# A change to a kernel

A Trainium2 kernel in raw Bass. Each change is traced through the code before it is run; then its result is given, and at the end why.

## The inputs

From the reference program:

~~~python
kernel_name = 'mk_gnn_preln_d2_gnn_r16_3212a0'
~~~

The reference program's inputs, by name, type and shape:

~~~text
x: float32 [6250, 16]
src: int32 [206250]
dst: int32 [206250]
edge_attr_16: float32 [206250, 16]
edge_type_230: int32 [206250]
L0_gnn_rel_weight: float32 [230, 16, 16]
L0_gnn_loop_weight: float32 [16, 16]
L0_gnn_rel_emb: float32 [230, 16]
L1_gnn_W_msg: float32 [16, 256]
L1_gnn_b_msg: float32 [256]
L1_gnn_W_attn: float32 [16, 256]
L1_gnn_b_attn: float32 [256]
~~~

## The kernel

This version passes the check below. Parts that the changes do not touch are left out, as marked.

~~~python
from contextlib import ExitStack
import concourse.bass as bass
from concourse import mybir
F32 = mybir.dt.float32
BF16 = mybir.dt.bfloat16
I32 = mybir.dt.int32
I16 = mybir.dt.int16
U32 = mybir.dt.uint32
ALU = mybir.AluOpType
ACT = mybir.ActivationFunctionType
AX = mybir.AxisListType
ds = bass.ds
N, D, E, R = 6250, 16, 206250, 230
PN = 125
C = N // PN
GP = 128
GC = -(-N // GP)
LASTP = N - (GC - 1) * GP
IO = D * D
BLK = 6
NBW = 8
S = BLK * NBW
MINB = 3
HALF = BLK // 2
NHW, MINH = 2 * NBW, 2 * MINB
NV = 128
# ... lines 27 to 29 left out
NW = 9 * WCH
KE = 6 * D + 4
HI, MID, LO = 0, 3 * D, 5 * D
# ... lines 33 to 35 left out
ROW = 110
NROW = E // ROW
# ... lines 38 to 43 stand in the diff
EPS = 1e-6
MIN_NORM = 1e-10
# ... lines 46 to 52 stand in the diff
            return ctx.enter_context(nc.sbuf_tensor(name, shape, dt))
        def sem(name):
            return ctx.enter_context(nc.semaphore(name))
        arena = sb("arena", [128, 2 * S * IO])
        def at(off, n, p=PN, dt=F32):
            v = arena[0:p, off:off + n]
            return v if dt is F32 else v.bitcast(dt)
# ... lines 60 to 70 left out
        src_sb = at(17300, EPP, dt=I32)
        htan6 = at(18960, C * KT // 2).bitcast(BF16).rearrange("p (c j k) -> p c j k", j=6, k=D + 1)
        winint, winpos = at(o, WCH, GC, I32), at(o + WCH, WCH, GC)
# ... lines 74 to 79 stand in the diff
            return at(o + NROW + (C + 1) * ROW + i * C * D, GC * D, GP).rearrange("p (c d) -> p c d", d=D)
# ... lines 81 to 87 stand in the diff
        tabtmp = stage[0:1, 4608:4608 + NW // 2].bitcast(I16)
        wraw, wres = stage[0:D + 1, 11100:11100 + 2 * IO], stage[0:D + 1, 11612:11612 + 2 * IO]
# ... lines 90 to 97 left out
        sl = work[0:GP, S * D:S * D + 6 * S].rearrange("p (j s) -> p j s", s=S)
        macc = work[0:GP, 0:BLK * IO].rearrange("p (s c) -> p s c", c=IO)
# ... lines 100 to 116 stand in the diff
        h2 = gtmp(4)
        lamsum = sb("lamsum", [GP, GC + 1])
        tabs = sb("tabs", [128, NW], I16)
        ident = sb("ident", [128, 128])
        identb = sb("identb", [128, 128], BF16)
        tri = sb("tri", [PN, PN])
        ones = sb("ones", [GP, GP])
# ... lines 124 to 130 stand in the diff
        iotaf = sb("iotaf", [GP, NV])
        firsts = sb("firsts", [PN, RPP])
        cnt = sb("cnt", [PN, C + 1])
        rowi = sb("rowi", [PN, C + 1], I32)
        start0 = sb("start0", [PN, C + 1])
        key = sb("key", [PN, C])
# ... lines 137 to 142 stand in the diff
        nrm = sb("nrm", [GP, 8, C])
        bstf = sb("bstf", [GP, 2])
        bst = sb("bst", [GP, 2], I32)
        rem = sb("rem", [GP, 2])
        keep = sb("keep", [GP, 2])
        keepbig = sb("keepbig", [GP, 2])
        blkidx = sb("blkidx", [GP, 2, S], I32)
# ... lines 150 to 161 stand in the diff
        psW = ctx.enter_context(nc.psum_tensor("psW", [128, 2, 1024], F32))
        psS = ctx.enter_context(nc.psum_tensor("psS", [128, 512], F32))
# ... lines 164 to 176 stand in the diff
        tgath, hgath = (m["tg0"], m["tg1"]), (m["hg0"], m["hg1"])
        block = ctx.enter_context(nc.Block())
        def bc(v, n):
            return v.unsqueeze(len(v.shape)).to_broadcast(list(v.shape) + [n])
# ... lines 181 to 183 left out
        def window(eng, k):
            v = eng.value_load(tabgn[:, ds(k, 1)], min_val=0, max_val=GC * NHW + NHW - 1)
            return v // NHW, v % NHW + 1
# ... lines 187 to 189 left out
        def _(sp):
            sp.dma_start(rec[:, :, 0:D], x.rearrange("(p c) d -> p c d", p=PN)).then_inc(m["x_in"], 16)
            sp.dma_start(dst_sb, dst.rearrange("(p e) -> p e", p=PN)).then_inc(m["dst_in"], 16)
            sp.wait_ge(m["wzero"], 1)
            sp.dma_start(relW[0:D, 0:RO].rearrange("i (r o) -> i r o", o=D), relw.rearrange("r i o -> i r o")).then_inc(m["relw_in"], 16)
            sp.dma_start(relW[D:D + 1, 0:RO], relemb.rearrange("(a r) o -> a (r o)", a=1)).then_inc(m["relw_in"], 16)
# ... lines 196 to 202 stand in the diff
            sp.wait_ge(m["rsplit"], 1)
            for j, part in enumerate((0, 1, 2, 0, 1, 0)):
                sp.dma_start(relW6[j * (D + 1):(j + 1) * (D + 1), :], rparts[:, part, :]).then_inc(m["relw6_in"], 16)
# ... lines 206 to 213 stand in the diff
                    sp.wait_ge(m["tbl_sb"], t * 8 + (4 * j + 4 + 2))
# ... lines 215 to 230 stand in the diff
            pool.memset(tri[:], 1.0).then_inc(m["init"], 1)
# ... lines 232 to 238 left out
            pool.wait_ge(m["firsts_ready"], 1)
            pool.dma_start(first_d.rearrange("(p c) -> p c", p=PN), firsts[:]).then_inc(m["firsts_dram"], 16)
# ... lines 241 to 243 left out
            for c in range(C + 1):
                pool.indirect_dma_start(out=dstblk[:, c, :], out_offset=None, in_=dst.rearrange("(r w) -> r w", w=ROW),
                                        in_offset=bass.IndirectOffsetOnAxis(ap=rowi[:, c:c + 1].bitcast(U32), axis=0)).then_inc(m["rows_in"], 16)
# ... lines 247 to 249 left out
            for c in range(C):
                pool.indirect_dma_start(out=info_d, out_offset=bass.IndirectOffsetOnAxis(ap=ranki[:, c:c + 1].bitcast(U32), axis=0),
                                        in_=rec[:, c, :], in_offset=None).then_inc(m["info_dram"], 16)
# ... lines 253 to 255 left out
            for a in (0, full // 2):
                pool.dma_start(info[:, a:a + full // 2, :],
                               info_d[a * GP:(a + full // 2) * GP, :].rearrange("(g p) w -> p g w", p=GP)).then_inc(m["info_in"], 16)
            pool.dma_start(info[0:LASTP, full, :], info_d[full * GP:N, :]).then_inc(m["info_in"], 16)
            pool.wait_ge(m["win_ready"], 16)
            pairs = pool.value_load(npair[0:1, 0:1], min_val=(GC + 1) // 2, max_val=NW // 2 - 2)
# ... lines 262 to 268 stand in the diff
            def pair_block(w, q):
                pool.wait_ge(m["bst_ready"], w + 1)
                pool.sem_inc(m["passed"], 1)
                pool.indirect_dma_start(out=blkidx[:, q, :], out_offset=None, in_=pairp_d.rearrange("(e a) -> e a", a=1),
                                        in_offset=bass.IndirectOffsetOnAxis(ap=bst[:, q:q + 1].bitcast(U32), axis=0)).then_inc(m["blk_in"], 16)
            def gather(rows, idx, q, b, n, done):
                for s in range(b * n, (b + 1) * n):
                    pool.indirect_dma_start(out=gath[:, q, s, :], out_offset=None, in_=rows,
                                            in_offset=bass.IndirectOffsetOnAxis(ap=idx[:, q, s:s + 1].bitcast(U32), axis=0)).then_inc(done[q], 16)
            pair_block(0, 0)
            with pool.Fori(0, pairs) as i:
                for q in range(2):
                    k = 2 * i + q
                    _, nh = window(pool, k)
                    pool.wait_ge(m["blk_in"], 16 * k + 16)
                    pool.wait_ge(m["l0_math"], k + 1)
                    pool.sem_inc(m["passed"], 1)
                    for b in range(MINH):
                        gather(table_d, blkidx, q, b, HALF, tgath)
                    if q:
                        pool.wait_ge(tgath[0], pool.snap(cum[0]) * (16 * HALF))
                        pool.sem_inc(m["passed"], 1)
                    else:
                        with pool.If(i > 0):
                            pool.wait_ge(tgath[1], pool.snap(cum[1]) * (16 * HALF))
                            pool.sem_inc(m["passed"], 1)
                    pair_block(k + 1, 1 - q)
                    for b in range(MINH, NHW):
                        with pool.If(nh > b):
                            gather(table_d, blkidx, q, b, HALF, tgath)
                    pool.reg_add(cum[q], cum[q], nh)
# ... lines 300 to 327 stand in the diff
                w = pool.snap(sent)
                pool.wait_ge(m["fin"], w + 1)
                pool.sem_inc(m["passed"], 1)
                with pool.If(w > 0):
                    pool.wait_ge(m["out_done"], w * 16)
                    pool.sem_inc(m["passed"], 1)
# ... lines 334 to 360 stand in the diff
        @block.tensor
        def _(pe):
# ... lines 363 to 389 left out
            nc.tensor.matmul(psS[0:PN, NV:2 * NV], tri[:], ncls, start=True, stop=True).then_inc(m["cls_ps"], 1)
# ... lines 391 to 397 left out
            pairs, nstep = steps(pe)
# ... lines 399 to 406 left out
            cumb, nhp = pe.alloc_register("cumBp"), pe.alloc_register("nhPrev")
# ... lines 408 to 414 stand in the diff
                    for j in range(8):
                        last = nc.tensor.transpose(psTb[0:KE, t % 3, j, 0:GP], efs[:, 8 * t + j, :], identb[0:GP, 0:GP])
                    last.then_inc(m["efT_ps"], 1)
# ... lines 418 to 423 left out
            def exp_sums(q, h):
                for s in range(h * HALF, (h + 1) * HALF):
                    nc.tensor.matmul(psS[0:GP, 0:IO], ident[0:GP, 0:GP], score[:, q, s, :], start=False, stop=False)
            def prod_sums(h):
# ... lines 428 to 434 stand in the diff
                for q in range(2):
                    k = 2 * i + q
                    _, nh = window(pe, k)
                    nb = blocks(nh)
                    tb, prev = pe.snap(cumb), pe.snap(nhp)
                    pe.wait_ge(m["efT_sb"], k * (S // 8) + (S // 8 + 3))
                    for h in range(NHW):
# ... lines 442 to 445 left out
                                weights(0, q, h, tb * 4)
# ... lines 447 to 457 stand in the diff
                            if h < MINH:
# ... lines 459 to 471 left out
            prev = pe.snap(nhp)
# ... lines 473 to 479 stand in the diff
            nc.scalar.activation(nrm[0:PN, 1, :], nrm[0:PN, 0, :], ACT.Sqrt).then_inc(m["std_ready"], 1)
# ... lines 481 to 483 left out
            nc.scalar.copy(rparts[:, 0, :], relW).then_inc(m["rhi_done"], 1)
            act.wait_ge(m["rres_done"], 1)
            nc.scalar.copy(rparts[:, 1, :], relW).then_inc(m["rmid_done"], 1)
# ... lines 487 to 494 left out
                        act.sem_inc(m["passed"], 1)
# ... lines 496 to 510 left out
            pairs = act.value_load(npair[0:1, 0:1], min_val=(GC + 1) // 2, max_val=NW // 2 - 2)
            with act.Fori(0, pairs) as i:
                for q in range(2):
# ... lines 514 to 517 left out
                    nc.scalar.activation(sl[:, 3, :], sl[:, 2, :], ACT.Tanh, scale=SQC).then_inc(m["th_ready"], 1)
# ... lines 519 to 522 left out
            act.wait_ge(m["hnorm"], 3)
# ... lines 524 to 552 stand in the diff
                        nc.scalar.activation(v, v, ACT.Exp).then_inc(m["exp_done"], 1)
                    with act.If(nh % 2 > 0):
                        act.wait_ge(m["sub_done"], tb + nb)
                        v = score[:, q, ds((nh - 1) // 2 * BLK, HALF), :]
                        nc.scalar.activation(v, v, ACT.Exp).then_inc(m["exp_done"], 1)
                    act.reg_add(cumb, cumb, nb)
        @block.vector
# ... lines 560 to 566 stand in the diff
            V.memset(urow[:, 0:IO], -BIG)
# ... lines 568 to 582 left out
            def tt(o, a, b, op):
                V.tensor_tensor(o, a, b, op)
                V.drain()
            def ts(o, a, s1, s2, op0, op1=None):
                if op1 is None:
                    V.tensor_scalar(o, a, s1, None, op0)
                else:
                    V.tensor_scalar(o, a, s1, s2, op0, op1)
                V.drain()
# ... lines 592 to 604 left out
            V.tensor_copy(firsts[:], dst_sb.rearrange("p (r w) -> p r w", w=ROW)[:, :, 0]).then_inc(m["firsts_ready"], 1)
# ... lines 606 to 630 left out
            V.tensor_tensor(relW, relW, rparts[:, 0, :], ALU.subtract)
# ... lines 632 to 637 stand in the diff
            V.tensor_copy(nodeid[:], nodei[:])
            V.tensor_copy(iotaf[:], iotai[:])
            V.drain()
            dve.wait_ge(m["firstrow_in"], 16)
# ... lines 642 to 645 left out
            ts(cnt[:], cnt[:], -1.0, 0.0, ALU.add, ALU.max)
# ... lines 647 to 652 stand in the diff
            V.drain()
# ... lines 654 to 725 left out
            V.tensor_copy(nidx[:, 0:GC - 1], info[:, 0:GC - 1, 2 * D + 2])
# ... lines 727 to 732 stand in the diff
            ts(col[:, 5:6], col[:, 5:6], -float(GC), None, ALU.add)
# ... lines 734 to 737 left out
            pairs, nstep = steps(dve)
# ... lines 739 to 759 left out
            deg = info[:, :, 2 * D + 1]
            def window_start(w, q, done):
                g, _ = window(dve, w)
                n = tabs[0:GP, ds(w, 1)]
                V.scalar_tensor_tensor(bstf[:, q:q + 1], n, float(S), start[:, ds(g, 1)], ALU.mult, ALU.add)
                V.scalar_tensor_tensor(rem[:, q:q + 1], n, -float(S), deg[:, ds(g, 1)], ALU.mult, ALU.add)
                V.tensor_scalar(keep[:, q:q + 1], n, 1.0, None, ALU.min)
                V.drain()
                V.tensor_scalar(keepbig[:, q:q + 1], keep[:, q:q + 1], -1.0, 2.0 * BIG, ALU.add, ALU.mult)
                V.tensor_scalar(bst[:, q:q + 1], bstf[:, q:q + 1], float(E), None, ALU.min)
                V.drain().then_inc(done, 1)
# ... lines 771 to 776 stand in the diff
                    k = 2 * i + q
                    G = gath[:, q, :, :]
                    g, nh = window(dve, k)
                    dve.reg_add(cum[q], cum[q], nh)
                    V.tensor_scalar(valid[:, q, :], iotaf[:, 0:S], rem[:, q:q + 1], None, ALU.is_lt)
                    if q:
                        dve.wait_ge(m["blk_in"], 16 * k)
                        dve.sem_inc(m["passed"], 1)
# ... lines 785 to 787 left out
                            dve.sem_inc(m["passed"], 1)
# ... lines 789 to 810 left out
                    V.tensor_tensor(numer[:, ds(g, 1), :].rearrange("p a d -> p (a d)"),
# ... lines 812 to 821 stand in the diff
            V.tensor_scalar(nrm[:, 0, 0:GC], deg[:, 0:GC], 1.0, None, ALU.max).then_inc(m["hnorm"], 1)
# ... lines 823 to 863 left out
            norm_relu(h2, xnew[:, 0:GC, :], gtmp(3), nrm[:, :, 0:GC], m["hnorm"], m["hnorm_out"], 3)
# ... lines 865 to 923 stand in the diff
                        hb = gath[:, q, ds(b * BLK + HALF * s, HALF), :]
                        V.tensor_tensor(dst_ap.rearrange("p s (i o) -> p s i o", o=D),
                                        psW[0:GP, s, 0:HALF * IO].rearrange("p (s i o) -> p s i o", i=D, o=D),
                                        bc(hb, D), ALU.mult).then_inc(m["w_free"], free)
# ... lines 928 to 930 left out
                        V.drain()
# ... lines 932 to 938 stand in the diff
                    with dve.If(odd > 0):
# ... lines 940 to 962 stand in the diff
                        for s in range(halves):
# ... lines 964 to 968 left out
                        V.tensor_tensor(pr, pr, blk.rearrange("p s c -> p (s c)"), ALU.mult).then_inc(m["q_ready"], 1)
# ... lines 970 to 972 left out
                        messages(last, 1)
# ... lines 974 to 981 stand in the diff
    import numpy as _np
# ... lines 983 to 991 left out
    scratch = [nc.dram_tensor(n, s, t, kind="Internal").ap() for n, s, t in (
# ... lines 993 to 997 left out
~~~

## The check

Each version is built for the chip and then run in the instruction-level simulator with its race detector on. The run must end, and the outputs must be finite and agree with the reference within bounds. A version can fail by a data race, a semaphore race, a deadlock, NaN or inf, wrong values, a read of memory that it has not written, or a refusal by the build. The simulator fills memory that was never written with NaN and refuses most reads of bytes that still belong to an earlier tile.

## Change 1, to the kernel above

~~~diff
--- before.py
+++ after.py
@@ -38,6 +38,9 @@
 RPP = NROW // PN
 EPP = E // PN
 INFO = 2 * D + 4
+ERP = E // PN
+ECH = 50
+CHR = ERP // ECH
 BIG = 2.0 ** 120
 CURV = 0.01
 SQC = 0.1
@@ -46,7 +49,8 @@
 BALL = 1e-5
 LN_EPS = 1e-5
 def build(nc, x, src, dst, efeat, etype, relw, loopw, relemb, wmsg, bmsg, wattn, battn, out, scratch):
-    table_d, srcp_d, pairp_d, efp_d, h2_d, first_d, info_d = scratch
+    table_d, srcp_d, pairp_d, _, h2_d, first_d, info_d = scratch
+    ef6_d = nc.dram_tensor("ef6", ((E + S) * KE,), BF16, kind="Internal").ap()
     ctx = ExitStack()
     with ctx:
         def sb(name, shape, dt=F32):
@@ -74,6 +78,9 @@
         winhot, winrel = at(o + 2 * WCH, WCH, GC), at(o + 3 * WCH, WCH, GC)
         lhs = at(21200, 3 * GP, GC).rearrange("p (j n) -> p j n", j=3)
         rec = at(22700, C * INFO).rearrange("p (c w) -> p c w", w=INFO)
+        efc = at(0, 2 * CHR * D).rearrange("p (q r d) -> p q r d", q=2, d=D)
+        efres = at(2 * CHR * D, CHR * D).rearrange("p (r d) -> p r d", d=D)
+        ef6 = at(3 * CHR * D, CHR * KE).bitcast(BF16).rearrange("p (q r k) -> p q r k", q=2, k=KE)
         def tmp(i):
             return at(o + NROW + (C + 1) * ROW + i * C * D, C * D).rearrange("p (c d) -> p c d", d=D)
         def gtmp(i):
@@ -81,7 +88,8 @@
         stage = sb("stage", [128, RING * BLK * IO + S * KE // 2 + S * GP])
         prod = stage[0:GP, 0:RING * BLK * IO]
         o2 = RING * BLK * IO
-        efs = stage[0:GP, o2:o2 + S * KE // 2].bitcast(BF16).rearrange("p (s k) -> p s k", k=KE)
+        efrow = stage[0:GP, o2:o2 + S * KE // 2].bitcast(BF16)
+        efs = efrow.rearrange("p (s k) -> p s k", k=KE)
         o2 += S * KE // 2
         efT = stage[0:KE, o2:o2 + S * GP].bitcast(BF16).rearrange("k (q s n) -> k q s n", q=2, n=GP)
         tabgn = stage[127:128, o2:o2 + NW // 2].bitcast(I16)
@@ -100,17 +108,14 @@
         def col256(j, n=1):
             return work[0:GP, BLK * IO + j * IO:BLK * IO + (j + n) * IO]
         mold, ratio = col256(0), col256(1)
-        mred = ratio
-        total = col256(2, 2).rearrange("p (a c) -> p a c", a=2)
-        mnew = col256(4, 2).rearrange("p (q c) -> p q c", q=2)
-        diff = col256(6, 2).rearrange("p (q c) -> p q c", q=2)
+        total = col256(2, 2)
+        mnew, diff = col256(4), col256(5)
         cfac = col256(8, 2).rearrange("p (q c) -> p q c", q=2)
         gath = sb("gath", [GP, 2, S, D])
         efraw = sb("efraw", [GP, 2, max(S * D, EPP // 2)])
         et_sb = efraw[0:PN, :, :].rearrange("p q n -> p (q n)")[:, 0:EPP].bitcast(I32)
         pair_sb = et_sb
-        efin = efraw[:, 0, 0:S * D].rearrange("p (s d) -> p s d", d=D)
-        efres = efraw[:, 1, 0:S * D].rearrange("p (s d) -> p s d", d=D)
+        carry = efraw[:, 0, 0:2 * IO]
         wst = sb("wst", [KE, 2 * IO], BF16)
         info = sb("info", [GP, GC + 1, INFO])
         xnew = sb("xnew", [GP, GC + 1, D])
@@ -124,7 +129,7 @@
         zero = sb("zero", [1, 512], BF16)
         urow = sb("urow", [1, 2 * IO], BF16)
         pad1 = sb("pad1", [1, D])
-        padrow = gath[0:1, 0, :, :].rearrange("p s d -> p (s d)")
+        padrow = gath[0:1, :, :, :].rearrange("p q s d -> p (q s d)")
         nodei = sb("nodei", [PN, C + 1], I32)
         nodeid = sb("nodeid", [PN, C + 1])
         iotai = sb("iotai", [GP, NV], I32)
@@ -137,6 +142,7 @@
         rank = sb("rank", [PN, C])
         ranki = sb("ranki", [PN, C], I32)
         nidx = sb("nidx", [GP, GC + 1], I32)
+        nidx1 = sb("nidx1", [GP, GC + 1], I32)
         col = sb("col", [GC, 8])
         npairf = sb("npairf", [GP, 1])
         npair = sb("npair", [GP, 1], I32)
@@ -150,12 +156,16 @@
         hidx = sb("hidx", [GP, 2, S], I32)
         valid = sb("valid", [GP, 2, S])
         wv = work[0:GP, 0:2 * WCH].rearrange("p (a n) -> p a n", a=2)
-        valid2 = sb("valid2", [GP, S])
+        winst = sb("winst", [GP, 2, 2])
+        winno = sb("winno", [GP, 2])
+        evalid = sb("evalid", [GP, S], I32)
+        ebst = sb("ebst", [GP, 2], I32)
+        erem = sb("erem", [GP, 2])
+        ekeep = sb("ekeep", [GP, 2])
+        ekeepbig = sb("ekeepbig", [GP, 2])
         npad = sb("npad", [GP, 1])
         lsum = sb("lsum", [GP, 1])
         nsum = sb("nsum", [GP, D])
-        gx = sb("gx", [GP, 2, D + 1])
-        gid = sb("gid", [GP, 2], I32)
         orow = sb("orow", [GP, 2, D])
         oidx = sb("oidx", [GP, 2], I32)
         ft = sb("ft", [GP, D])
@@ -164,13 +174,13 @@
         psT = ctx.enter_context(nc.psum_tensor("psT", [128, 12, 128], F32))
         psTb = psT[:, :, :].rearrange("p a n -> p (a n)").bitcast(BF16).rearrange("p (t s n) -> p t s n", t=3, n=128)
         names = ("x_in dst_in edges_in relw_in wts_in wzero pads_ready const var_ready std_ready htan_ready hT_ps hT_sb "
-                 "tbl_ps tbl_sb tbl_out0 tbl_out1 firsts_ready firsts_dram firstrow_in rows_ready rows_in "
-                 "cls_ready cls_ps pair_ready pair_out srcp_out efp_out pad_out "
+                 "srcp_ready tbl_ps tbl_sb tbl_out0 tbl_out1 firsts_ready firsts_dram firstrow_in rows_ready rows_in "
+                 "cls_ready cls_ps pair_ready pair_out srcp_out pad_out efc_in0 efc_in1 ef6_split ef6_out0 ef6_out1 "
                  "loop_ready rhi_done rres_done rmid_done rsplit relw6_in rec_ready info_dram info_in deg_T plan_col plan_ps "
                  "win_ready win_hot win_ps "
                  "passed tab_ready wraw_in wsplit win_iota loop_n loop_t "
                  "bst_ready blk_in tg0 tg1 l0_math n2_ready th_ready hnorm hnorm_out h2_ready h2_out "
-                 "bst1_ready src_in ef_in idx_ready hi_done res_done mid_done lo_done valid_in "
+                 "keep_ready src_in ef_in valid_in mold_ready tot_done carry_done "
                  "hg0 hg1 h_free efT_ps efT_sb w_ready w_free d_ready c_ready "
                  "sub_done exp_done q_ready q_free sum_done sum_read fin out_done init").split()
         m = {n: sem("s_" + n) for n in names}
@@ -196,7 +206,6 @@
             sp.dma_start(relW[0:D, RO:RO + D], loopw).then_inc(m["relw_in"], 16)
             sp.dma_start(src_sb, src.rearrange("(p e) -> p e", p=PN)).then_inc(m["edges_in"], 16)
             sp.dma_start(et_sb, etype.rearrange("(p e) -> p e", p=PN)).then_inc(m["edges_in"], 16)
-            sp.dma_start(srcp_d[0:E].rearrange("(a b) -> a b", b=250), src.rearrange("(a b) -> a b", b=250)).then_inc(m["srcp_out"], 16)
             for j, (wt, bias) in enumerate(((wattn, battn), (wmsg, bmsg))):
                 sp.dma_start(wraw[0:D, j * IO:(j + 1) * IO], wt).then_inc(m["wraw_in"], 16)
                 sp.dma_start(wraw[D:D + 1, j * IO:(j + 1) * IO], bias.rearrange("(a c) -> a c", a=1)).then_inc(m["wraw_in"], 16)
@@ -206,8 +215,12 @@
             sp.wait_ge(m["pads_ready"], 1)
             sp.dma_start(srcp_d[E:E + S].rearrange("(a b) -> a b", a=1), padrow[:, 0:S].bitcast(I32)).then_inc(m["pad_out"], 16)
             sp.dma_start(pairp_d[E:E + S].rearrange("(a b) -> a b", a=1), padrow[:, 0:S].bitcast(I32)).then_inc(m["pad_out"], 16)
-            sp.dma_start(efp_d[E * D:(E + S) * D].rearrange("(a b) -> a b", a=1), padrow).then_inc(m["pad_out"], 16)
-            sp.dma_start(h2_d[N:N + 1, :], pad1[:]).then_inc(m["pad_out"], 16)
+            for a in range(2):
+                sp.dma_start(ef6_d[E * KE + a * (S * KE // 2):E * KE + (a + 1) * (S * KE // 2)].rearrange("(a b) -> a b", a=1),
+                             padrow[:, 0:S * KE // 4].bitcast(BF16)).then_inc(m["pad_out"], 16)
+            sp.dma_start(h2_d[0:1, :], pad1[:]).then_inc(m["pad_out"], 16)
+            sp.wait_ge(m["srcp_ready"], 1)
+            sp.dma_start(srcp_d[0:E].rearrange("(p e) -> p e", p=PN), src_sb).then_inc(m["srcp_out"], 16)
             rows = table_d.rearrange("(p c r) d -> p c (r d)", p=PN, c=C)
             with sp.Fori(0, C // 2) as t:
                 for j in range(2):
@@ -215,16 +228,34 @@
                     for a, b in ((0, 112), (112, PN)):
                         sp.dma_start(rows[a:b, ds(2 * t + j, 1), :].rearrange("p a n -> p (a n)"),
                                      tbl[a:b, j, :]).then_inc(m[f"tbl_out{j}"], 16)
-            sp.dma_start(efp_d[0:E * D].rearrange("(a b) -> a b", b=1375),
-                         efeat.rearrange("e d -> (e d)").rearrange("(a b) -> a b", b=1375)).then_inc(m["efp_out"], 16)
             sp.wait_ge(m["wsplit"], 1)
             for j, part in enumerate((0, 1, 2, 0, 1, 0)):
                 sp.dma_start(wst[j * D:(j + 1) * D, :], wparts[0:D, part, :]).then_inc(m["wts_in"], 16)
             for part in range(3):
                 sp.dma_start(wst[6 * D + part:6 * D + part + 1, :], wparts[D:D + 1, part, :]).then_inc(m["wts_in"], 16)
             sp.dma_start(wst[KE - 1:KE, :], urow[:]).then_inc(m["wts_in"], 16)
-            sp.wait_ge(m["efp_out"], 16)
             sp.wait_ge(m["wts_in"], 16 * 10)
+            sp.wait_ge(m["tbl_out0"], 2 * 16 * (C // 2))
+            sp.wait_ge(m["tbl_out1"], 2 * 16 * (C // 2))
+            efrows = efeat.rearrange("(p c r) d -> p c (r d)", p=PN, c=ECH)
+            ef6rows = ef6_d[0:E * KE].rearrange("(p c n) -> p c n", p=PN, c=ECH)
+            def chunk_in(c, j):
+                sp.dma_start(efc[:, j, :, :].rearrange("p r d -> p (r d)"), efrows[:, c, :]).then_inc(m[f"efc_in{j}"], 16)
+            for j in range(2):
+                chunk_in(j, j)
+            def chunk_out(rows, j):
+                sp.dma_start(rows, ef6[:, j, :, :].rearrange("p r k -> p (r k)")).then_inc(m[f"ef6_out{j}"], 16)
+            with sp.Fori(0, ECH // 2 - 1) as t:
+                for j in range(2):
+                    sp.wait_ge(m["ef6_split"], t * 2 + (j + 1))
+                    chunk_out(ef6rows[:, ds(2 * t + j, 1), :].rearrange("p a n -> p (a n)"), j)
+                    sp.dma_start(efc[:, j, :, :].rearrange("p r d -> p (r d)"),
+                                 efrows[:, ds(2 * t + (j + 2), 1), :].rearrange("p a n -> p (a n)")).then_inc(m[f"efc_in{j}"], 16)
+            for j in range(2):
+                sp.wait_ge(m["ef6_split"], ECH - 1 + j)
+                chunk_out(ef6rows[:, ECH - 2 + j, :], j)
+            for j in range(2):
+                sp.wait_ge(m[f"ef6_out{j}"], 16 * (ECH // 2))
         @block.gpsimd
         def _(pool):
             pool.memset(ident[:], 0.0).then_inc(m["init"], 1)
@@ -262,7 +293,7 @@
             pool.wait_ge(m["tbl_out0"], 2 * 16 * (C // 2))
             pool.wait_ge(m["tbl_out1"], 2 * 16 * (C // 2))
             pool.wait_ge(m["pair_out"], 16)
-            pool.wait_ge(m["pad_out"], 16 * 4)
+            pool.wait_ge(m["pad_out"], 16 * 5)
             cum = [pool.alloc_register("cumP0"), pool.alloc_register("cumP1")]
             for r in cum:
                 pool.reg_mov(r, 0)
@@ -300,28 +331,53 @@
             pool.wait_ge(m["blk_in"], pairs * 32 + 16)
             pool.sem_inc(m["passed"], 1)
             pool.wait_ge(m["srcp_out"], 16)
-            pool.wait_ge(m["efp_out"], 16)
-            def edge_block(w, q, first=False):
-                pool.wait_ge(m["bst1_ready"], w + 1)
-                if not first:
-                    pool.wait_ge(m["res_done"], w)
+            pool.wait_ge(m["ef6_out0"], 16 * (ECH // 2))
+            pool.wait_ge(m["ef6_out1"], 16 * (ECH // 2))
+            G = nc.gpsimd
+            def edge_start(w, q):
+                g, _ = window(pool, w)
+                G.tensor_copy(winst[:, q, :].unsqueeze(1), info[:, ds(g, 1), 2 * D:2 * D + 2])
+                G.tensor_copy(winno[:, q:q + 1], tabs[0:GP, ds(w, 1)])
+                G.drain()
+                G.tensor_scalar(erem[:, q:q + 1], winno[:, q:q + 1], -float(S), winst[:, q, 1:2], ALU.mult, ALU.add)
+                G.tensor_scalar(winst[:, q, 0:1], winno[:, q:q + 1], float(S), winst[:, q, 0:1], ALU.mult, ALU.add)
+                G.tensor_scalar(ekeep[:, q:q + 1], winno[:, q:q + 1], 1.0, None, ALU.min)
+                G.drain()
+                G.tensor_scalar(ekeepbig[:, q:q + 1], ekeep[:, q:q + 1], -1.0, 2.0 * BIG, ALU.add, ALU.mult)
+                G.tensor_scalar(ebst[:, q:q + 1], winst[:, q, 0:1], float(E), None, ALU.min)
+                G.drain().then_inc(m["keep_ready"], 1)
+            def src_block(q):
+                pool.indirect_dma_start(out=blkidx[:, q, :], out_offset=None, in_=srcp_d.rearrange("(e a) -> e a", a=1),
+                                        in_offset=bass.IndirectOffsetOnAxis(ap=ebst[:, q:q + 1].bitcast(U32), axis=0)).then_inc(m["src_in"], 16)
+            def edge_rows(q):
+                pool.indirect_dma_start(out=efrow, out_offset=None, in_=ef6_d.rearrange("(e k) -> e k", k=KE),
+                                        in_offset=bass.IndirectOffsetOnAxis(ap=ebst[:, q:q + 1].bitcast(U32), axis=0)).then_inc(m["ef_in"], 16)
+            def edge_ids(w, q):
+                pool.wait_ge(m["src_in"], 16 * w + 16)
                 pool.sem_inc(m["passed"], 1)
-                off = bass.IndirectOffsetOnAxis(ap=bst[:, q:q + 1].bitcast(U32), axis=0)
-                pool.indirect_dma_start(out=blkidx[:, q, :], out_offset=None, in_=srcp_d.rearrange("(e a) -> e a", a=1),
-                                        in_offset=off).then_inc(m["src_in"], 16)
-                pool.indirect_dma_start(out=efraw[:, 0, 0:S * D], out_offset=None, in_=efp_d.rearrange("(e d) -> e d", d=D),
-                                        in_offset=off).then_inc(m["ef_in"], 16)
-            edge_block(0, 0, first=True)
+                G.tensor_scalar(evalid[:], iotaf[:, 0:S], erem[:, q:q + 1], None, ALU.is_lt)
+                G.drain()
+                G.tensor_tensor(hidx[:, q, :], blkidx[:, q, :], evalid[:], ALU.mult)
+                G.drain()
+            def edge_valid(w, q):
+                pool.wait_ge(m["ef_in"], 16 * w + 16)
+                pool.sem_inc(m["passed"], 1)
+                G.tensor_scalar(efs[:, :, KE - 1], iotaf[:, 0:S], erem[:, q:q + 1], None, ALU.is_ge)
+                G.drain().then_inc(m["valid_in"], 1)
+            def carry_over(w, q):
+                pool.wait_ge(m["tot_done"], w + 1)
+                pool.wait_ge(m["c_ready"], w + 1)
+                G.tensor_tensor(carry.rearrange("p (a c) -> p a c", a=2), total.rearrange("p (a c) -> p a c", a=2),
+                                cfac[:, q, :].unsqueeze(1).to_broadcast([GP, 2, IO]), ALU.mult).then_inc(m["carry_done"], 1)
+            edge_start(0, 0)
+            src_block(0)
+            edge_rows(0)
             pool.wait_ge(m["h2_ready"], 1)
             for c in range(GC):
-                pool.indirect_dma_start(out=h2_d, out_offset=bass.IndirectOffsetOnAxis(ap=nidx[:, c:c + 1].bitcast(U32), axis=0),
-                                        in_=h2[:, c, :], in_offset=None, bounds_check=N - 1, oob_is_err=False).then_inc(m["h2_out"], 16)
-            def residue(w):
-                pool.wait_ge(m["hi_done"], w + 1)
-                nc.gpsimd.tensor_tensor(efres, efin, efs[:, :, HI:HI + D], ALU.subtract).then_inc(m["res_done"], 1)
-            def last_part(w):
-                pool.wait_ge(m["mid_done"], w + 1)
-                nc.gpsimd.tensor_tensor(efs[:, :, LO:LO + D], efres, efs[:, :, MID:MID + D], ALU.subtract).then_inc(m["lo_done"], 1)
+                pool.indirect_dma_start(out=h2_d, out_offset=bass.IndirectOffsetOnAxis(ap=nidx1[:, c:c + 1].bitcast(U32), axis=0),
+                                        in_=h2[:, c, :], in_offset=None, bounds_check=N, oob_is_err=False).then_inc(m["h2_out"], 16)
+            edge_ids(0, 0)
+            edge_valid(0, 0)
             sent = pool.alloc_register("sent")
             pool.reg_mov(sent, 0)
             def scatter(q):
@@ -334,27 +390,52 @@
                 pool.indirect_dma_start(out=out, out_offset=bass.IndirectOffsetOnAxis(ap=oidx[:, q:q + 1].bitcast(U32), axis=0),
                                         in_=orow[:, q, :], in_offset=None, bounds_check=N - 1, oob_is_err=False).then_inc(m["out_done"], 16)
                 pool.reg_add(sent, sent, 1)
+            for r in cum:
+                pool.reg_mov(r, 0)
             pool.wait_ge(m["h2_out"], 16 * GC)
             with pool.Fori(0, pairs) as i:
                 for q in range(2):
                     k = 2 * i + q
                     _, nh = window(pool, k)
-                    pool.wait_ge(m["idx_ready"], k + 1)
                     pool.wait_ge(m["h_free"], k + 1)
                     pool.sem_inc(m["passed"], 1)
-                    residue(k)
-                    edge_block(k + 1, 1 - q)
                     for b in range(MINH):
                         gather(h2_d, hidx, q, b, HALF, hgath)
-                        if b == MINH // 2 - 1:
-                            last_part(k)
+                        if b == 1:
+                            pool.wait_ge(m["mold_ready"], k + 1)
+                            pool.sem_inc(m["passed"], 1)
+                            edge_start(k + 1, 1 - q)
+                            src_block(1 - q)
+                        if b == 2:
+                            if q:
+                                edge_valid(k, q)
+                            else:
+                                with pool.If(i > 0):
+                                    edge_valid(k, q)
                     for b in range(MINH, NHW):
                         with pool.If(nh > b):
                             gather(h2_d, hidx, q, b, HALF, hgath)
+                    if q:
+                        pool.wait_ge(hgath[0], pool.snap(cum[0]) * (16 * HALF))
+                        pool.sem_inc(m["passed"], 1)
+                    else:
+                        with pool.If(i > 0):
+                            pool.wait_ge(hgath[1], pool.snap(cum[1]) * (16 * HALF))
+                            pool.sem_inc(m["passed"], 1)
+                    pool.reg_add(cum[q], cum[q], nh)
+                    edge_ids(k + 1, 1 - q)
+                    pool.wait_ge(m["efT_ps"], k * (S // 8) + (S // 8))
+                    pool.sem_inc(m["passed"], 1)
+                    edge_rows(1 - q)
+                    if q:
+                        carry_over(k - 1, 0)
+                    else:
+                        with pool.If(i > 0):
+                            carry_over(k - 1, 1)
                     with pool.If(i > 0):
                         scatter(q)
-            residue(2 * pairs)
-            last_part(2 * pairs)
+            edge_valid(2 * pairs, 0)
+            carry_over(2 * pairs - 1, 1)
             for q in range(2):
                 scatter(q)
             pool.wait_ge(m["out_done"], pairs * 32)
@@ -408,7 +489,6 @@
             pe.reg_mov(cumb, 0)
             pe.reg_mov(nhp, 0)
             def transposes(w):
-                pe.wait_ge(m["lo_done"], w + 1)
                 pe.wait_ge(m["valid_in"], w + 1)
                 for t in range(S // 8):
                     pe.wait_ge(m["efT_sb"], w * (S // 8) + (t + 1))
@@ -428,7 +508,9 @@
                 for s in range(HALF):
                     c0 = (h % (2 * RING) * HALF + s) * IO
                     nc.tensor.matmul(psS[0:GP, IO:2 * IO], ident[0:GP, 0:GP], prod[:, c0:c0 + IO], start=False, stop=False)
-            def close_sums():
+            def close_sums(w):
+                pe.wait_ge(m["carry_done"], w + 1)
+                nc.tensor.matmul(psS[0:GP, :], ident[0:GP, 0:GP], carry, start=False, stop=False)
                 nc.tensor.matmul(psS[0:GP, :], zero[:, 0:GP], zero[:], start=False, stop=True).then_inc(m["sum_done"], 1)
             transposes(0)
             with pe.Fori(0, pairs) as i:
@@ -447,11 +529,12 @@
                         with pe.If(prev > h):
                             exp_sums(1 - q, h)
                     with pe.If(prev > 0):
-                        close_sums()
+                        close_sums(k - 1)
                     for h in range(2):
                         weights(IO, q, h, tb * 4 + nb * 2)
                     transposes(k + 1)
                     pe.wait_ge(m["sum_read"], k + 1)
+                    pe.wait_ge(m["tot_done"], k + 1)
                     nc.tensor.matmul(psS[0:GP, :], zero[:, 0:GP], zero[:], start=True, stop=False)
                     for b in range(NBW):
                         for h in range(2 * b + 2, min(2 * b + 4, NHW)):
@@ -473,7 +556,7 @@
             for h in range(NHW):
                 with pe.If(prev > h):
                     exp_sums(1, h)
-            close_sums()
+            close_sums(2 * pairs - 1)
         @block.scalar
         def _(act):
             act.wait_ge(m["var_ready"], 1)
@@ -524,29 +607,31 @@
             nc.scalar.activation(nrm[:, 1, 0:GC], nrm[:, 0, 0:GC], ACT.Sqrt).then_inc(m["hnorm_out"], 1)
             cumb = act.alloc_register("cumBa")
             act.reg_mov(cumb, 0)
-            def split(w):
-                act.wait_ge(m["ef_in"], 16 * w + 16)
-                nc.scalar.copy(efs[:, :, HI:MID].rearrange("p s (t d) -> p s t d", d=D),
-                               efin.unsqueeze(2).to_broadcast([GP, S, 3, D])).then_inc(m["hi_done"], 1)
-                act.wait_ge(m["res_done"], w + 1)
-                nc.scalar.copy(efs[:, :, MID:LO].rearrange("p s (t d) -> p s t d", d=D),
-                               efres.unsqueeze(2).to_broadcast([GP, S, 2, D])).then_inc(m["mid_done"], 1)
             def copies(w, q):
                 for t in range(S // 8):
                     act.wait_ge(m["efT_ps"], w * (S // 8) + (t + 1))
                     nc.scalar.copy(efT[:, q, 8 * t:8 * t + 8, 0:GP], psTb[0:KE, t % 3, :, 0:GP]).then_inc(m["efT_sb"], 1)
-            split(0)
+            act.wait_ge(m["d_ready"], 1)
             copies(0, 0)
             with act.Fori(0, pairs) as i:
                 for q in range(2):
                     k = 2 * i + q
-                    split(k + 1)
-                    copies(k + 1, 1 - q)
+                    act.wait_ge(m["keep_ready"], k + 1)
+                    nc.scalar.activation(mold, mnew, ACT.Identity, bias=ekeepbig[:, q:q + 1],
+                                         scale=ekeep[:, q:q + 1]).then_inc(m["mold_ready"], 1)
                     _, nh = window(act, k)
                     nb = blocks(nh)
                     tb = act.snap(cumb)
-                    act.wait_ge(m["d_ready"], k + 1)
-                    nc.scalar.activation(cfac[:, q, :], diff[:, q, :], ACT.Exp).then_inc(m["c_ready"], 1)
+                    act.wait_ge(m["d_ready"], k + 2)
+                    nc.scalar.activation(cfac[:, q, :], diff, ACT.Exp).then_inc(m["c_ready"], 1)
+                    if q:
+                        act.wait_ge(m["sum_done"], k)
+                        nc.scalar.copy(total, psS[0:GP, :]).then_inc(m["tot_done"], 1)
+                    else:
+                        with act.If(i > 0):
+                            act.wait_ge(m["sum_done"], k)
+                            nc.scalar.copy(total, psS[0:GP, :]).then_inc(m["tot_done"], 1)
+                    copies(k + 1, 1 - q)
                     with act.Fori(0, nh // 2) as b:
                         act.wait_ge(m["sub_done"], tb + b + 1)
                         v = score[:, q, ds(b * BLK, BLK), :]
@@ -560,7 +645,7 @@
         def _(dve):
             V = nc.vector
             for name, n in (("tbl_sb", 2), ("l0_math", 2), ("h_free", 2), ("efT_sb", 3), ("w_free", 2), ("q_free", RING),
-                            ("sum_read", 1)):
+                            ("sum_read", 1), ("tot_done", 1), ("mold_ready", 1)):
                 dve.sem_inc(m[name], n)
             V.memset(relW[:, RO:RO + D], 0.0)
             V.drain().then_inc(m["wzero"], 1)
@@ -632,6 +717,8 @@
             V.drain().then_inc(m["rres_done"], 1)
             dve.wait_ge(m["edges_in"], 32)
             V.scalar_tensor_tensor(pair_sb, src_sb, float(R), et_sb, ALU.mult, ALU.add).then_inc(m["pair_ready"], 1)
+            V.drain()
+            V.tensor_scalar(src_sb, src_sb, 1.0, None, ALU.add).then_inc(m["srcp_ready"], 1)
             dve.wait_ge(m["rmid_done"], 1)
             V.tensor_tensor(rparts[:, 2, :], relW, rparts[:, 1, :], ALU.subtract)
             V.drain().then_inc(m["rsplit"], 1)
@@ -647,6 +734,7 @@
             V.tensor_copy(rowi[:], cnt[:]).then_inc(m["rows_ready"], 1)
             dve.wait_ge(m["hT_ps"], (C + 7) // 8)
             dve.wait_ge(m["rows_in"], 16 * (C + 1))
+            dve.wait_ge(m["srcp_out"], 16)
             tt(less, dstblk, bc(nodeid[:], ROW), ALU.is_lt)
             row_sum(start0[:], less)
             V.scalar_tensor_tensor(start0[:], cnt[:], float(ROW), start0[:], ALU.mult, ALU.add)
@@ -727,6 +815,9 @@
             V.tensor_copy(nidx[:, GC - 1:GC + 1], npad[:, :].to_broadcast([GP, 2]))
             V.drain()
             V.tensor_copy(nidx[0:LASTP, GC - 1:GC], info[0:LASTP, GC - 1, 2 * D + 2:2 * D + 3])
+            V.drain()
+            V.tensor_scalar(nidx1[:], nidx[:], 1.0, None, ALU.add)
+            V.tensor_scalar(info[:, :, 2 * D + 3], info[:, :, 2 * D + 1], 1.0, None, ALU.min)
             ts(col[:, 5:6], nodeid[0:GC, 0:1], 1.0 / C, None, ALU.mult)
             ts(col[:, 5:6], col[:, 5:6], MAGIC, None, ALU.add)
             ts(col[:, 5:6], col[:, 5:6], -MAGIC, None, ALU.add)
@@ -771,6 +862,22 @@
             cum = [dve.alloc_register("cumV0"), dve.alloc_register("cumV1")]
             for r in cum:
                 dve.reg_mov(r, 0)
+            def split_chunk(t, j):
+                dve.wait_ge(m[f"efc_in{j}"], t * 16 + 16)
+                raw = efc[:, j, :, :]
+                V.tensor_copy(ef6[:, j, :, HI:MID].rearrange("p r (t d) -> p r t d", d=D),
+                              raw.unsqueeze(2).to_broadcast([PN, CHR, 3, D]))
+                V.drain()
+                tt(efres, raw, ef6[:, j, :, HI:HI + D], ALU.subtract)
+                V.tensor_copy(ef6[:, j, :, MID:LO].rearrange("p r (t d) -> p r t d", d=D),
+                              efres.unsqueeze(2).to_broadcast([PN, CHR, 2, D]))
+                V.drain()
+                V.tensor_tensor(ef6[:, j, :, LO:LO + D], efres, ef6[:, j, :, MID:MID + D], ALU.subtract)
+                V.drain().then_inc(m["ef6_split"], 1)
+            dve.wait_ge(m["tbl_out0"], 2 * 16 * (C // 2))
+            dve.wait_ge(m["tbl_out1"], 2 * 16 * (C // 2))
+            V.memset(ef6[:, :, :, 6 * D:6 * D + 3], 1.0)
+            V.memset(ef6[:, :, :, KE - 1:KE], 0.0)
             window_start(0, 0, m["bst_ready"])
             with dve.Fori(0, pairs) as i:
                 for q in range(2):
@@ -812,10 +919,13 @@
                                     numer[:, ds(g, 1), :].rearrange("p a d -> p (a d)"), nsum[:], ALU.add)
                     V.tensor_tensor(lamsum[:, ds(g, 1)], lamsum[:, ds(g, 1)], lsum[:], ALU.add)
                     V.drain()
+                    with dve.If(i < ECH // 2):
+                        with dve.If(i > 0):
+                            dve.wait_ge(m[f"ef6_out{q}"], i * 16)
+                            dve.sem_inc(m["passed"], 1)
+                        split_chunk(i, q)
             dve.wait_ge(m["blk_in"], pairs * 32 + 16)
             dve.sem_inc(m["passed"], 1)
-            window_start(0, 0, m["bst1_ready"])
-            window_start(1, 1, m["bst1_ready"])
             A, B, T = gtmp(0), gtmp(1), gtmp(2)
             X0, Y = info[:, 0:GC, 0:D], info[:, 0:GC, D:2 * D]
             n0, n1, n2, n3, n4, n5 = (nrm[:, j, 0:GC] for j in (2, 3, 4, 5, 6, 7))
@@ -865,59 +975,43 @@
             V.drain().then_inc(m["h2_ready"], 1)
             V.memset(mnew, 0.0)
             V.memset(total, 0.0)
-            V.drain()
+            V.drain().then_inc(m["d_ready"], 1)
             sent = dve.alloc_register("sentV")
             dve.reg_mov(sent, 0)
             cumb, cumh = dve.alloc_register("cumBv"), dve.alloc_register("cumHv")
-            dve.reg_mov(cumb, 0)
-            dve.reg_mov(cumh, 0)
-            for r in cum:
+            code, gprev = dve.alloc_register("codeV"), dve.alloc_register("gPrevV")
+            for r in cum + [cumb, cumh, gprev]:
                 dve.reg_mov(r, 0)
-            def edge_ids(w, q):
-                dve.wait_ge(m["src_in"], 16 * w + 16)
-                ts(valid[:, q, :], iotaf[:, 0:S], rem[:, q:q + 1], None, ALU.is_lt)
-                V.scalar_tensor_tensor(valid2[:], blkidx[:, q, :], -float(N), valid[:, q, :], ALU.add, ALU.mult)
-                V.drain()
-                V.tensor_scalar(hidx[:, q, :], valid2[:], float(N), None, ALU.add)
-                V.drain().then_inc(m["idx_ready"], 1)
-            def edge_valid(w, q):
-                V.tensor_copy(efs[:, :, 6 * D:6 * D + 3], bc(valid[:, q, :], 3))
-                V.tensor_scalar(efs[:, :, KE - 1], valid[:, q, :], -1.0, 1.0, ALU.mult, ALU.add)
-                V.drain().then_inc(m["valid_in"], 1)
-            def finish(q, n):
-                dve.wait_ge(m["c_ready"], n)
-                tt(total, total, cfac[:, q, :].unsqueeze(1).to_broadcast([GP, 2, IO]), ALU.mult)
+            def next_code(k):
+                dve.reg_mov(code, dve.value_load(tabgn[:, ds(k, 1)], min_val=0, max_val=GC * NHW + NHW - 1))
+            def finish(q, n, k):
                 dve.wait_ge(m["sum_done"], n)
-                V.tensor_tensor(total, total, psS[0:GP, :].rearrange("p (a c) -> p a c", a=2), ALU.add)
+                V.reciprocal(ratio, psS[0:GP, 0:IO])
+                if k is not None:
+                    next_code(k)
+                V.drain()
+                V.tensor_tensor(ratio, ratio, psS[0:GP, IO:2 * IO], ALU.mult)
                 V.drain().then_inc(m["sum_read"], 1)
-                V.reciprocal(ratio, total[:, 0, :])
-                V.drain()
-                tt(ratio, ratio, total[:, 1, :], ALU.mult)
                 row_sum(ft[:], ratio.rearrange("p (i o) -> p o i", o=D))
-                V.scalar_tensor_tensor(orow[:, q, :], ft[:], gx[:, q, D:D + 1], gx[:, q, 0:D], ALU.mult, ALU.add)
-                V.tensor_copy(oidx[:, q:q + 1], gid[:, q:q + 1])
+                g = dve.snap(gprev, min_val=0, max_val=GC)
+                V.scalar_tensor_tensor(orow[:, q, :], ft[:], info[:, ds(g, 1), 2 * D + 3],
+                                       xnew[:, ds(g, 1), :].rearrange("p a d -> p (a d)"), ALU.mult, ALU.add)
+                V.tensor_copy(oidx[:, q:q + 1], nidx[:, ds(g, 1)])
                 V.drain().then_inc(m["fin"], 1)
             def row_free():
                 dve.reg_add(sent, sent, 16)
                 dve.wait_ge(m["out_done"], dve.snap(sent))
                 dve.sem_inc(m["passed"], 1)
-            edge_ids(0, 0)
-            edge_valid(0, 0)
+            next_code(0)
             with dve.Fori(0, pairs) as i:
                 for q in range(2):
                     k = 2 * i + q
-                    edge_ids(k + 1, 1 - q)
-                    g, nh = window(dve, k)
+                    v = dve.snap(code, min_val=0, max_val=GC * NHW + NHW - 1)
+                    g, nh = v // NHW, v % NHW + 1
                     nb = blocks(nh)
                     last, odd = (nh - 1) // 2, nh % 2
                     tb, th = dve.snap(cumb), dve.snap(cumh)
                     dve.reg_add(cum[q], cum[q], nh)
-                    V.tensor_scalar(mold, mnew[:, 1 - q, :], keep[:, q:q + 1], keepbig[:, q:q + 1], ALU.mult, ALU.add)
-                    V.tensor_copy(gx[:, q, 0:D], xnew[:, ds(g, 1), :].rearrange("p a d -> p (a d)"))
-                    V.tensor_scalar(gx[:, q, D:D + 1], deg[:, ds(g, 1)], 1.0, None, ALU.min)
-                    V.tensor_copy(gid[:, q:q + 1], nidx[:, ds(g, 1)])
-                    V.drain()
-                    window_start(k + 2, q, m["bst1_ready"])
                     dve.wait_ge(hgath[q], dve.snap(cum[q]) * (16 * HALF))
                     def times_h(dst_ap, b, s, at0, free=1):
                         dve.wait_ge(m["w_ready"], at0 + (s + 1))
@@ -932,7 +1026,6 @@
                     scores(0)
                     scores(1)
                     V.tensor_tensor(macc, score[:, q, 0:BLK, :], score[:, q, BLK:2 * BLK, :], ALU.max)
-                    edge_valid(k + 1, 1 - q)
                     with dve.Fori(2, nh // 2) as b:
                         scores(b)
                         V.tensor_tensor(macc, macc, score[:, q, ds(b * BLK, BLK), :], ALU.max)
@@ -940,23 +1033,28 @@
                         scores(last, 1)
                         V.tensor_tensor(macc[:, 0:HALF, :], macc[:, 0:HALF, :], score[:, q, ds(last * BLK, HALF), :], ALU.max)
                     V.drain()
-                    V.tensor_reduce(mred, macc.rearrange("p s c -> p c s"), AX.X, ALU.max)
+                    tt(macc[:, 0:HALF, :], macc[:, 0:HALF, :], macc[:, HALF:BLK, :], ALU.max)
+                    dve.wait_ge(m["mold_ready"], k + 2)
+                    V.tensor_tensor(macc[:, 0, :], macc[:, 0, :], macc[:, 1, :], ALU.max)
+                    V.tensor_tensor(macc[:, 2, :], macc[:, 2, :], mold, ALU.max)
                     V.drain()
-                    tt(mnew[:, q, :], mred, mold, ALU.max)
-                    V.tensor_tensor(diff[:, q, :], mold, mnew[:, q, :], ALU.subtract).then_inc(m["d_ready"], 1)
+                    tt(mnew, macc[:, 0, :], macc[:, 2, :], ALU.max)
+                    V.tensor_tensor(diff, mold, mnew, ALU.subtract).then_inc(m["d_ready"], 1)
                     if q:
                         with dve.If(i > 0):
                             row_free()
-                        finish(0, k)
+                        finish(0, k, k + 1)
                     else:
                         with dve.If(i > 1):
                             row_free()
                         with dve.If(i > 0):
-                            finish(1, k)
+                            finish(1, k, k + 1)
+                        with dve.Else():
+                            next_code(1)
                     def messages(b, halves=2):
                         n = halves * HALF
                         blk = score[:, q, ds(b * BLK, n), :]
-                        V.tensor_tensor(blk, blk, mnew[:, q, :].unsqueeze(1).to_broadcast([GP, n, IO]),
+                        V.tensor_tensor(blk, blk, mnew.unsqueeze(1).to_broadcast([GP, n, IO]),
                                         ALU.subtract).then_inc(m["sub_done"], 1)
                         dve.wait_ge(m["q_free"], tb + b + 1)
                         par = (b % RING) * (BLK * IO)
@@ -974,8 +1072,9 @@
                     V.drain().then_inc(m["h_free"], 1)
                     dve.reg_add(cumb, cumb, nb)
                     dve.reg_add(cumh, cumh, nh)
+                    dve.reg_mov(gprev, g)
             row_free()
-            finish(1, pairs * 2)
+            finish(1, pairs * 2, None)
 _INS = ["x", "src", "dst", "edge_attr_16", "edge_type_230", "L0_gnn_rel_weight", "L0_gnn_loop_weight", "L0_gnn_rel_emb",
         "L1_gnn_W_msg", "L1_gnn_b_msg", "L1_gnn_W_attn", "L1_gnn_b_attn"]
 def kernel(**inputs):
~~~

### Trace

1. Hunks in order.
- Constants: ERP=1650, ECH=50, CHR=33.
- New DRAM `ef6_d`, (E+S)*100 bf16.
- Arena views `efc` (floats 0..1056), `efres` (1056..1584), `ef6` (1584..4884).
- `efrow` names the flat `efs`.
- `total` (work columns 2,3), single `mnew` (4), `diff` (5).
- `carry` = `efraw[:,0,0:512]`; `padrow` covers both `gath` halves; `nidx1` and small tiles added.
- Semaphores exchanged.
- SP: `srcp_d` from `src_sb`, two ef6 pads, `h2_d[0:1]` pad, chunk pipeline.
- Pool: `pad_out` 80; `edge_start`, `src_block`, `edge_rows`, `edge_ids`, `edge_valid`, `carry_over`; layer-1 loop reordered.
- PE: `lo_done` wait gone; `close_sums` adds a `carry` matmul; `tot_done` wait.
- ACT: `mold` activation, `total` copy from psS.
- DVE: seeds `tot_done`=1, `mold_ready`=1; src+1; `nidx1`; `split_chunk`; `finish` reads psS directly; max tree.

2. Shapes and counts. `ef6`: 3300 floats = 6600 bf16 = 2*33*100. 125*50*33 = E. Each pad is 2400 bf16 = 1200 floats of `padrow`, which holds 1536; the memset of `padrow` is left out. `pad_out`: 1+1+2+1 = 5 DMAs = 80. New SBUF tiles are under 1 KiB; no sum. These agree.

3. Chunk pipeline. DVE runs `split_chunk(i,q)` for i<25, so 50 splits need pairs≥25; `min_val=(GC+1)//2` = 25. At t=0, j=0 SP waits `ef6_split`≥1, sends chunk 0, loads chunk 2 into `efc[:,0]`, whose readers drained before the increment. At t=23, j=1 it waits 48, sends chunk 47, loads 49; the tail waits 49 and 50. DVE at i=1 waits `ef6_out{q}`≥16 before rewriting `ef6[:,q]`, and `efc_in` 32. Each `efc_in{j}` load is issued after the split that consumed the previous one. Totals 400 match Pool's waits. The memsets of columns 96..99 are drained before `ef6_split`. The arena bytes are released by `tbl_out0/1`; their earlier owners are left out. The pipeline closes.

4. `src_sb`. The +1 follows `V.drain()` after the `pair_sb` read; SP waits `srcp_ready`; DVE waits `srcp_out` before `less`. SP waits for `srcp_ready` ahead of the table loop, and DVE raises it after `rres_done`, which needs nothing later from SP. `hidx` = (src+1)*valid, so invalid edges read row 0, the pad; `nidx1` scatters to rows 1..N with `bounds_check=N`. Indices are consistent.

5. Pool operand legality. `G.tensor_tensor(hidx, blkidx, evalid, mult)` has all operands int32. `carry_over` touches `carry`, `total`, `cfac`, all SBUF. `G.tensor_scalar(erem, winno, -S, winst[:,q,1:2], mult, add)` mixes an immediate and an fp32 pointer; the Trainium skill does not say whether the builder accepts that on Pool, nor a register-offset `info[:, ds(g,1), ...]` source. This stays a build risk.

6. `mold_ready`. Seed 1; ACT trip k makes k+2. Pool trip k waits k+1 before `edge_start(k+1,1-q)` rewrites `ekeep[:,1-q]`, last read by ACT trip k-1, whose increment gives k+1. DVE waits k+2 before reading `mold` and writing `mnew`. Matched.

7. `mold` activation at trip k reads `mnew`, writes `mold`. Is DVE trip k-1 done with both? ACT trip k-1 waited `d_ready`≥k+1, raised by the `diff` instruction that read `mold` and followed the drained `mnew` write. For k=0 `act.wait_ge(m["d_ready"], 1)` follows the memsets. `diff` is rewritten at DVE trip k+1 after `mold_ready`≥k+3, raised on completion of an ACT instruction later in the strict FIFO queue than the Exp of trip k. Closed through that chain.

8. `keep_ready`. Increments: prologue 1, then `edge_start(k+1)` gives k+2. ACT trip k waits k+1. Can increment k+2 come unordered with that wait? It is issued after `mold_ready`≥k+1, which ACT trip k-1 raises, so increment k+2 may land before ACT reaches its wait for k+1, but after increment k+1 on the same queue with drains between. The count stays monotone from one producer; reaching k+1 always means window k is written.

9. `carry_over(w)`. It waits `tot_done`≥w+1 and `c_ready`≥w+1, and writes `total`*`cfac[w%2]`. Seed 1; ACT trip k≥1 waits `sum_done`≥k and copies psS after window k-1, giving `tot_done`=k+1. So value w+1 means `total` holds sums through window w-1. For w=0 the seed alone meets the wait, and `total` comes from DVE's memset, ordered by `d_ready` → ACT → `c_ready`≥1. `close_sums(w)` waits `carry_done`≥w+1. ACT rewrites `total` at trip w+1 after `sum_done`≥w+1, which follows `carry_done`. Pool rewrites `carry` at w+1 after `tot_done`≥w+2, which follows that `sum_done`. `cfac[:,q]` is rewritten at trip w+2, after ACT's trip w+1 wait on `sum_done`. The arithmetic matches the old recurrence.

10. psS is `[128,512]` fp32, one 2 KiB bank. Writers: PE. After `close_sums(k-1)` raises `sum_done` to k, two readers wake:
- ACT trip k: `act.wait_ge(m["sum_done"], k)`, then `nc.scalar.copy(total, psS[0:GP, :])`.
- DVE trip k: `finish(.,k,..)`: `dve.wait_ge(m["sum_done"], n)` with n=k, then `V.reciprocal(ratio, psS[0:GP, 0:IO])` and the multiply with `psS[0:GP, IO:2*IO]`.
PE's next start waits both `sum_read` and `tot_done`, so write against read is covered.

11. Is ACT's read ordered against DVE's reads? At k=1, DVE raises `d_ready`=3 and enters `finish(0,1,2)`. ACT waits `d_ready`≥3, runs Exp, waits `sum_done`≥1, copies. DVE's waits before the reciprocal: `mold_ready`≥3 (ACT's earlier `mold` instruction), `out_done` at i>0, `sum_done`. None is `tot_done`; the old `c_ready` wait is removed. ACT's waits: `keep_ready`, `d_ready`, `sum_done`; none is `sum_read`. All these lines are printed. Both read partitions 0..127 of the same bank, released by the same increment. The Trainium skill, "PSUM — Partial Sum Buffer", states that a ScalarE read with a VectorE read on one bank × quadrant raises a collision, even at disjoint columns, and that colliding readers get wrong data. The passing code had DVE as sole reader of these sums. This is an unordered bank conflict, present at every k≥1.

12. Can a deadlock come before k=1? Pool trip 0: six gathers, `edge_start(1)` after the seed, `edge_ids(1)`, `efT_ps`≥6 from `transposes(0)` (needs `valid_in` 1, prologue), `edge_rows(1)`. Trip 1: `edge_valid(1)` lets PE's `transposes(1)` in trip 0 run. Pool trip 1 then waits `efT_ps`≥12, met by it. `carry_over(0)` needs `c_ready` 1 from ACT trip 0, needing `d_ready` 2 from DVE scores, whose weights precede `transposes(1)`. PE trip 1 reaches `close_sums(0)`. `h_free` seed 2 admits both Pool trips. No cycle, so step 11 is reached.

13. `efrow` reuse: `edge_rows` for k+1 waits `efT_ps`≥6(k+1), all transposes of window k; `edge_valid` writes column 99 after `ef_in`. Ordered.

14. Weighing. Build refusal from step 5 would come first but is only possible. The psS read-read overlap of step 11 is structurally unordered on every window from k=1, and the check counts PSUM bank conflicts as races. The forecast is a data race there; a pass is likely only if read-read bank sharing goes unflagged.

Verdict before the run: it fails with a data race (chance of passing: 30 in 100).

### Result

The version failed with a data race.

~~~text
PsumBankConflict: PSUM bank conflict (core 0): Activation READ(psS) and the earlier DVE READ(psS) both use PSUM bank 4, partitions 0-31, and nothing orders them: the earlier instruction is DVE instruction #1715 and engine Activation is only synchronized with DVE instructions through #1714.
Prior Instruction I-5342 : DVE Reciprocal wait:S[s_sum_done]>=R[DVE_tmp_5338] out=[dt.float32@work_set+1792:[[4096, 128], [1, 256]]] in=[dt.float32@psS_set:[[512, 128], [1, 256]]] 
Current Instruction I-3895 : ACT TensorCopy wait:S[s_sum_done]>=R[Activation_tmp_3754] out=[dt.float32@work_set+2048:[[4096, 128], [1, 512]]] in=[dt.float32@psS_set:[[512, 128], [1, 512]]]  update:S[s_tot_done]++1
~~~

## Trying a fix

Step 11 found this: DVE #1715 is `V.reciprocal` in `finish`, the Activation read is `nc.scalar.copy(total, psS[0:GP, :])`, both in bank 4. ACT knows DVE only through #1714. A repair must place the copy after the drain that raises `sum_read`.

~~~diff
--- before.py
+++ after.py
@@ -627,8 +627,10 @@
                     if q:
                         act.wait_ge(m["sum_done"], k)
+                        act.wait_ge(m["sum_read"], k + 1)
                         nc.scalar.copy(total, psS[0:GP, :]).then_inc(m["tot_done"], 1)
                     else:
                         with act.If(i > 0):
                             act.wait_ge(m["sum_done"], k)
+                            act.wait_ge(m["sum_read"], k + 1)
                             nc.scalar.copy(total, psS[0:GP, :]).then_inc(m["tot_done"], 1)
                     copies(k + 1, 1 - q)
~~~

With its seed of 1, `sum_read` reaches k+1 after both DVE reads of trip k. The next DVE read follows `sum_done` k+1, which needs `carry_done` and so `tot_done` k+1, so the reverse order holds. `finish` at trip k needs only ACT's `mold` instruction of that trip and a scatter from Pool trip k-1, so no cycle forms. The remaining risk is a later fault in the reordered loop that the first conflict hid. Chance of passing: 82 in 100.

The patched version passed the check.

The patched version passed, so both arms of the `total` copy are now ordered after DVE's reads; it was not run on a chip. The patch cures the fault. It gives up overlap between this copy, with the `copies(k + 1, 1 - q)` behind it, and those reads. The kept `sum_done` wait is implied by the new one. The forecast's "needs only" is false: `finish` also needs `sum_done` ≥ k, hence `carry_done` k from Pool trip k. Its "must" is too strong: a DVE wait for `tot_done` ≥ k+1 before the reciprocal would order the two reads the other way round.

## Why change 1 failed

The rule is in the message and in the Trainium skill, "PSUM — Partial Sum Buffer": two engines on one bank × quadrant at once collide, reads against reads included. That page reports error status 1004 and mostly wrong data for colliding readers, so a run on the chip could read wrong sums when the two reads overlap (not run). Before the change DVE alone read the closed sums.

The trace in hindsight. The forecast of a data race was right. Steps 10 and 11 decided it, and their conclusion holds. The list of DVE waits in step 11 is incomplete: `hgath[q]` and `w_ready` also come before the reciprocal, and neither waits for ACT's copy of that trip. The result settles the build doubt of step 5: the Pool operands were accepted. It also settles the doubt of step 14: read against read on one bank is flagged. Steps 2 and 3 rested on left-out lines (the `padrow` memset, the earlier owners of the arena bytes); the patched version keeps that code and passes, so the check raises nothing there.

To carry over. When a change adds a ScalarE or VectorE reader to a PSUM bank and 32-partition quadrant that the other engine already reads, check that one read is ordered after the other's completion, by a direct wait or through a chain of waits. A shared wait on the matmul's semaphore orders each against TensorE but not against each other.
